# A change to a kernel

A Trainium2 kernel in Tile for eight cores. Each change is traced through the code before it is run; then its result is given, and at the end why.

## The inputs

From the reference program:

~~~python
kernel_name = 'mk_seq_postln_d1_jaxref_r4_e660eb'
~~~

The reference program's inputs, by name, type and shape, before any split over the cores:

~~~text
L0_attn_x: bfloat16 [4, 1024, 256]
L0_attn_norm_scale: bfloat16 [256]
L0_attn_w_in: bfloat16 [256, 1024]
L0_attn_conv_w: bfloat16 [4, 1, 512]
L0_attn_conv_b: bfloat16 [512]
L0_attn_A_log: bfloat16 [512, 16]
L0_attn_D: bfloat16 [512]
L0_attn_w_xproj: bfloat16 [512, 48]
L0_attn_w_dt: bfloat16 [16, 512]
L0_attn_b_dt: bfloat16 [512]
L0_attn_w_out: bfloat16 [512, 256]
L0_ffn_norm_weight: bfloat16 [256]
L0_ffn_router_w: bfloat16 [8, 256]
L0_ffn_sw1: bfloat16 [256, 1024]
L0_ffn_sb1: bfloat16 [1024]
L0_ffn_sw2: bfloat16 [1024, 256]
L0_ffn_sb2: bfloat16 [256]
L0_ffn_ew1: bfloat16 [8, 256, 1024]
L0_ffn_eb1: bfloat16 [8, 1024]
L0_ffn_ew2: bfloat16 [8, 1024, 256]
L0_ffn_eb2: bfloat16 [8, 256]
~~~

## The kernel

This version passes the check below.

~~~python
import contextlib
import concourse.tile as tile
import concourse.bass as bass
from concourse import mybir
from concourse.kernels.custom_comms.mesh import (
    tile_mesh_allgather_device,
    tile_mesh_alltoall_device,
)
BF = mybir.dt.bfloat16
F32 = mybir.dt.float32
FR = mybir.dt.float32r
A = mybir.AluOpType
F = mybir.ActivationFunctionType
AX = mybir.AxisListType
GROUPS = [list(range(8))]
T = 256
NCH = 4
NB = T // 128
EARLY = [8, 0, 1, 2, 3, 4]
LATE = [5, 6, 7]
EORDER = [8, 0, 1, 2, 3, 4, 5, 6, 7]
def input_shard_spec():
    return {
        "L0_attn_A_log": ("core_a", None),
        "L0_attn_D": ("core_a",),
        "L0_attn_b_dt": ("core_a",),
        "L0_attn_w_dt": (None, "core_a"),
    }
def kernel(tc, ins, outs):
    nc = tc.nc
    V, S, G, PE = nc.vector, nc.scalar, nc.gpsimd, nc.tensor
    P = lambda n: ins["L0_attn_" + n].ap()
    Q = lambda n: ins["L0_ffn_" + n].ap()
    out = outs[0]
    pid = nc.sync.partition_id()
    b = nc.sync.snap(pid % 4)
    h = nc.sync.snap(pid // 4)
    hoff = nc.sync.snap(h * 256)
    ooff = nc.sync.snap(256 - h * 256)
    with contextlib.ExitStack() as st:
        pool = lambda name, bufs, **k: st.enter_context(tc.tile_pool(name=name, bufs=bufs, **k))
        cst = pool("cst", 1)
        dram = pool("dram", 2, space=bass.MemoryType.DRAM)
        ps = pool("ps", 1, space=bass.MemoryType.PSUM)
        sb = pool("sb", 2)
        frcm = tc.tile_pool(name="frp", bufs=1)
        frp = frcm.__enter__()
        st.enter_context(tc.manual_schedule(engines={mybir.EngineType.Activation, mybir.EngineType.SP}))
        W = lambda shape: ps.tile(shape, F32, name="w", tag="w", bufs=5)
        dma = nc.sync.dma_start
        col = lambda ap: ap.rearrange("(k p) -> p k", p=128)
        x_sb = frp.tile([128, 8, 256], BF, name="x_sb")
        xv = P("x")[bass.ds(b, 1), :, :].rearrange("o (n p) d -> p (o n) d", p=128)
        dma(out=x_sb[:, 0:2, :], in_=xv[:, 0:2, :])
        w_in = P("w_in").rearrange("(k p) c -> p k c", p=128)
        win_sb = frp.tile([128, 2, 768], BF, name="win_sb")
        dma(out=win_sb[:, :, 0:256], in_=w_in[:, :, bass.ds(hoff, 256)])
        cw = P("conv_w").rearrange("k o c -> o k c")
        cwb = frp.tile([128, 4, 512], BF, name="cwb")
        dma(out=cwb[:, :, 0:256], in_=cw[:, :, bass.ds(hoff, 256)].broadcast_to([128, 4, 256]))
        dma(out=win_sb[:, :, 256:512], in_=w_in[:, :, bass.ds(ooff, 256)])
        dma(out=cwb[:, :, 256:512], in_=cw[:, :, bass.ds(ooff, 256)].broadcast_to([128, 4, 256]))
        ns_bf = frp.tile([128, 2], BF, name="ns_bf")
        dma(out=ns_bf[:], in_=col(P("norm_scale")))
        cb_bf = frp.tile([128, 4], BF, name="cb_bf")
        dma(out=cb_bf[:, 0:2], in_=col(P("conv_b")[bass.ds(hoff, 256)]))
        dma(out=cb_bf[:, 2:4], in_=col(P("conv_b")[bass.ds(ooff, 256)]))
        wx_bf = frp.tile([128, 4, 48], BF, name="wx_bf")
        wxp = P("w_xproj")
        dma(out=wx_bf[:, 0:2, :], in_=wxp[bass.ds(hoff, 256), :].rearrange("(k p) n -> p k n", p=128))
        dma(out=wx_bf[:, 2:4, :], in_=wxp[bass.ds(ooff, 256), :].rearrange("(k p) n -> p k n", p=128))
        wdt_bf = frp.tile([16, 256], BF, name="wdt_bf")
        dma(out=wdt_bf[:], in_=P("w_dt"))
        bdt_bf = frp.tile([128, 2], BF, name="bdt_bf")
        dma(out=bdt_bf[:], in_=col(P("b_dt")))
        alog_bf = frp.tile([128, 2, 16], BF, name="alog_bf")
        dma(out=alog_bf[:], in_=P("A_log").rearrange("(k p) n -> p k n", p=128))
        d_bf = frp.tile([128, 2], BF, name="d_bf")
        dma(out=d_bf[:], in_=col(P("D")))
        dma(out=win_sb[:, :, 512:768], in_=w_in[:, :, bass.ds(nc.sync.snap(hoff + 512), 256)])
        dma(out=x_sb[:, 2:8, :], in_=xv[:, 2:8, :])
        identf = cst.tile([128, 128], F32, name="identf")
        G.memset(identf[:], 1.0)
        G.affine_select(out=identf[:], in_=identf[:], compare_op=A.is_equal, fill=0.0, base=0, pattern=[[-1, 128]], channel_multiplier=1)
        ident = cst.tile([128, 128], FR, name="ident")
        V.tensor_copy(ident[:], identf[:])
        neghalf = cst.tile([128, 8], F32, name="neghalf")
        G.memset(neghalf[:], -0.5)
        iota8 = cst.tile([128, 8], F32, name="iota8")
        G.iota(iota8[:], pattern=[[1, 8]], base=0, channel_multiplier=0, allow_small_or_imprecise_dtypes=True)
        zero = cst.tile([128, 8], F32, name="zero")
        G.memset(zero[:], 0.0)
        def f32of(src, shape, name, eng=G, dt=F32):
            t = cst.tile(shape, dt, name=name)
            eng.tensor_copy(t[:], src[:])
            return t
        hnT = frp.tile([128, 2, 3 + 1024], FR, name="hnT")
        for k in range(2):
            G.tensor_copy(hnT[:, k, 0:3], zero[:, 0:3])
        ss = cst.tile([128, 8], F32, name="ss")
        rr = cst.tile([128, 8], F32, name="rr")
        ns = cst.tile([128, 2], F32, name="ns")
        V.tensor_copy(ns[:], ns_bf[:])
        def rms_stat(j0, j1):
            n = j1 - j0
            sq = frp.tile([128, n, 256], F32, name="sqf", bufs=1)
            V.tensor_tensor(sq[:], x_sb[:, j0:j1, :], x_sb[:, j0:j1, :], A.mult)
            V.reduce_sum(ss[:, j0:j1], sq[:], axis=AX.X)
            G.tensor_scalar(ss[:, j0:j1], ss[:, j0:j1], 1.0 / 256, 1e-5, A.mult, A.add)
            G.tensor_tensor(rr[:, j0:j1], ss[:, j0:j1], neghalf[:, 0:n], A.pow)
        def rms_apply(i, act):
            hn = frp.tile([128, 256], FR, name="hn", bufs=2)
            V.tensor_scalar(hn[:], x_sb[:, i, :], rr[:, i : i + 1], None, A.mult)
            pt = W([128, 2, 128])
            for k in range(2):
                PE.matmul(pt[:, k, :], hn[:, 128 * k : 128 * k + 128], ident[:], start=True, stop=True)
            for k in range(2):
                o = hnT[:, k, 3 + 128 * i : 3 + 128 * i + 128]
                if act:
                    S.activation(o, pt[:, k, :], F.Copy, scale=ns[:, k : k + 1])
                else:
                    V.tensor_scalar(o, pt[:, k, :], ns[:, k : k + 1], None, A.mult)
        rms_stat(0, 2)
        wk = frp.tile([128, 2, 4, 512], FR, name="wk")
        for hh in range(2):
            for k in range(2):
                sl = slice(256 * hh, 256 * hh + 256)
                for tp in range(2):
                    eng = V if k == 0 else G
                    tsl = slice(2 * tp, 2 * tp + 2)
                    eng.tensor_tensor(wk[:, k, tsl, sl], win_sb[:, k, None, sl].broadcast_to([128, 2, 256]), cwb[:, tsl, sl], A.mult)
        rms_apply(0, True)
        rms_apply(1, True)
        cb = f32of(cb_bf, [128, 4], "cb", V)
        wx = f32of(wx_bf, [128, 4, 48], "wx", V, dt=FR)
        wdt = f32of(wdt_bf, [16, 256], "wdt", V, dt=FR)
        bdt = f32of(bdt_bf, [128, 2], "bdt", V)
        an = cst.tile([128, 2, 16], F32, name="an")
        S.activation(an[:], alog_bf[:], F.Exp)
        V.tensor_scalar(an[:], an[:], -1.0, None, A.mult)
        df = f32of(d_bf, [128, 2], "df")
        diagD = cst.tile([128, 2, 128], FR, name="diagD")
        for k in range(2):
            G.tensor_scalar(diagD[:, k, :], identf[:], df[:, k : k + 1], 1.0, A.mult, A.mult)
        wres = frp.tile([128, 2, 256], FR, name="wres")
        G.tensor_copy(wres[:], win_sb[:, :, 512:768])
        carry = [[cst.tile([128, 16], F32, name=f"carry{p}{g}") for g in range(2)] for p in range(2)]
        L = {"w": {}}
        def load_expert(e, pl):
            t1 = pl.tile([128, 2, 1024], BF, name=f"w1_{e}", bufs=1)
            s1 = Q("sw1") if e == 8 else Q("ew1")[e]
            dma(out=t1[:], in_=s1.rearrange("(k p) n -> p k n", p=128))
            t2 = pl.tile([128, 8, 256], BF, name=f"w2_{e}", bufs=1)
            s2 = Q("sw2") if e == 8 else Q("ew2")[e]
            dma(out=t2[:], in_=s2.rearrange("(k p) n -> p k n", p=128))
            L["w"][e] = (t1, t2)
        ch = {j: {} for j in range(NCH)}
        def conv(j):
            c = ch[j]
            t0 = j * T
            xs = sb.tile([128, 2, T], FR, name="xs", bufs=3)
            xo = frp.tile([128, 2, T], FR, name="xo", bufs=3)
            for g in range(4):
                pc = W([128, T])
                i = 0
                for k in range(2):
                    for tap in range(4):
                        PE.matmul(pc[:], wk[:, k, tap, 128 * g : 128 * g + 128], hnT[:, k, t0 + tap : t0 + tap + T], start=i == 0, stop=i == 7)
                        i += 1
                S.activation((xs if g < 2 else xo)[:, g % 2, :], pc[:], F.Silu, bias=cb[:, g : g + 1])
            c["xs"], c["xo"] = xs, xo
        def convres(j):
            c = ch[j]
            t0 = j * T
            res = sb.tile([128, 2, T], F32, name="res", bufs=4)
            pc = W([128, 2, T])
            for g in range(2):
                for k in range(2):
                    PE.matmul(pc[:, g, :], wres[:, k, 128 * g : 128 * g + 128], hnT[:, k, t0 + 3 : t0 + 3 + T], start=k == 0, stop=k == 1)
            S.activation(res[:], pc[:], F.Silu)
            c["res"] = res
        def proj(j):
            c = ch[j]
            xg = lambda g: (c["xs"] if g < 2 else c["xo"])[:, g % 2, :]
            pp = W([48, T])
            for g in range(4):
                PE.matmul(pp[:], wx[:, g, :], xg(g), start=g == 0, stop=g == 3)
            pr = sb.tile([48, T], FR, name="pr", bufs=3)
            V.tensor_copy(pr[:], pp[:])
            pb = W([128, NB, 16])
            for tb in range(NB):
                for g in range(4):
                    PE.matmul(pb[:, tb, :], xg(g)[:, 128 * tb : 128 * tb + 128], wx[:, g, 16:32], start=g == 0, stop=g == 3)
            bT = sb.tile([128, NB, 16], F32, name="bT", bufs=4)
            V.tensor_copy(bT[:], pb[:])
            cd = dram.tile([16, T], F32, name="cd", bufs=4)
            dma(out=cd[:], in_=pr[32:48, :].bitcast(F32))
            c["pr"], c["bT"], c["cd"] = pr, bT, cd
        def delta(j):
            c = ch[j]
            pd = W([128, 2, T])
            for g in range(2):
                PE.matmul(pd[:, g, :], wdt[:, 128 * g : 128 * g + 128], c["pr"][0:16, :], start=True, stop=True)
            dl = sb.tile([128, 2, T], F32, name="dl", bufs=4)
            for g in range(2):
                S.activation(dl[:, g, :], pd[:, g, :], F.Softplus, bias=bdt[:, g : g + 1])
            c["dl"] = dl
        def ufront(j):
            c = ch[j]
            u = sb.tile([128, 2, T], FR, name="u", bufs=1)
            V.tensor_tensor(u[:], c["dl"][:], c["xs"][:].bitcast(F32), A.mult)
            uT = sb.tile([128, NB, 2, 128], FR, name="uT", bufs=2)
            pu = W([128, NB, 2, 128])
            for tb in range(NB):
                for g in range(2):
                    PE.matmul(pu[:, tb, g, :], u[:, g, 128 * tb : 128 * tb + 128], ident[:], start=True, stop=True)
            S.activation(uT[:], pu[:], F.Copy)
            c["uT"] = uT
        def mkdiag(j, n0):
            c = ch[j]
            r = []
            for tb in range(NB):
                dg = sb.tile([128, 4, 128], FR, name="dg", bufs=6)
                eng = V if j == 0 else G
                eng.tensor_tensor(dg[:], identf[:, None, :].broadcast_to([128, 4, 128]), c["bT"][:, tb, n0 : n0 + 4, None].broadcast_to([128, 4, 128]), A.mult)
                r.append(dg)
            c["dg", n0] = r
        def bcast(j, n0):
            t = sb.tile([128, 4, T], F32, name="cbc", bufs=3)
            dma(out=t[:], in_=ch[j]["cd"][n0 : n0 + 4, :][None].broadcast_to([128, 4, T]))
            ch[j]["cb", n0] = t
        NQ = 8 * NCH
        qd = lambda s: (s // 8, 4 * ((s % 8) // 2), s % 2)
        def q_exp(s):
            j, n0, g = qd(s)
            c = ch[j]
            for n in range(n0, n0 + 4):
                a = sb.tile([128, T], F32, name="a", bufs=10)
                S.activation(a[:], c["dl"][:, g, :], F.Exp, scale=an[:, g, n : n + 1])
                c["a", g, n] = a
        def q_ub(s):
            j, n0, g = qd(s)
            c = ch[j]
            if g == 0 and n0 == 0:
                c["y"] = ps.tile([128, 2, T], F32, name="y", tag="y", bufs=1)
                c["os"] = sb.tile([128, 8, 2, T // 8], FR, name="osend", bufs=1)
            ubs = []
            for m in range(2):
                ub = ps.tile([128, 2, T], F32, name="ub", tag="ub", bufs=2)
                for tb in range(NB):
                    PE.matmul(ub[:, :, 128 * tb : 128 * tb + 128], c["uT"][:, tb, g, :], c["dg", n0][tb][:, 2 * m : 2 * m + 2, :], start=True, stop=True)
                ubs.append(ub)
            c["ub"] = ubs
        def q_scan(s):
            j, n0, g = qd(s)
            c = ch[j]
            ht = sb.tile([128, 4, T], F32, name="ht", bufs=2)
            for n in range(4):
                init = 0.0 if j == 0 else carry[(j - 1) % 2][g][:, n0 + n : n0 + n + 1]
                V.tensor_tensor_scan(ht[:, n, :], c["a", g, n0 + n][:], c["ub"][n // 2][:, n % 2, :], init, A.mult, A.add)
            if j < NCH - 1:
                V.tensor_copy(carry[j % 2][g][:, n0 : n0 + 4], ht[:, :, T - 1])
            hc = sb.tile([128, 4, T], FR, name="hc", bufs=2)
            G.tensor_tensor(hc[:], ht[:], c["cb", n0][:], A.mult)
            c["hc", n0, g] = hc
        def q_sum(s):
            j, n0, g = qd(s)
            c = ch[j]
            if n0 == 0:
                PE.matmul(c["y"][:, g, :], diagD[:, g, :], c["xs"][:, g, :], start=g == 0, stop=False, skip_group_check=True)
            hc = c["hc", n0, g]
            for n in range(4):
                PE.matmul(c["y"][:, g, :], ident[:], hc[:, n, :], start=False, stop=n0 + n == 15, skip_group_check=True)
            if n0 == 12:
                V.tensor_tensor(
                    c["os"][:, :, g, :],
                    c["y"][:, g, :].rearrange("p (s i) -> p s i", s=8),
                    c["res"][:, g, :].rearrange("p (s i) -> p s i", s=8),
                    A.mult,
                )
                if g == 1:
                    recv = sb.tile([128, 2, 8, T // 8], FR, name="recv", bufs=1)
                    tile_mesh_alltoall_device(tc, recv[:], c["os"][:], "R p S g i -> S p g R i", replica_groups=GROUPS)
                    push_ffn(j, recv, s)
        def layernorm(src, dst, eps):
            lt = L["late"]
            stt = lt.tile([128, 6], F32, name="bst")
            V.bn_stats(stt[:], src[:])
            mv = lt.tile([128, 2], F32, name="bmv")
            V.bn_aggr(mv[:], stt[:])
            ve = lt.tile([128, 1], F32, name="bve")
            G.tensor_scalar(ve[:], mv[:, 1:2], 1.0, eps, A.mult, A.add)
            rs = lt.tile([128, 1], F32, name="brs")
            G.tensor_tensor(rs[:], ve[:], neghalf[:, 0:1], A.pow)
            V.tensor_scalar(dst[:], src[:], mv[:, 0:1], rs[:], A.subtract, A.mult)
        def ffn_a(s, j, recv):
            lt = L["late"]
            po = W([128, 256])
            rv = recv[:].rearrange("p g (h b) i -> p h g (b i)", h=2)
            for hh in range(2):
                for g in range(2):
                    PE.matmul(po[:], rv[:, hh, g, :], wout[:, 2 * hh + g, :], start=hh + g == 0, stop=hh + g == 2)
            y1 = lt.tile([128, 256], F32, name="y1")
            V.scalar_tensor_tensor(y1[:], x_own[:, j, :], 2.0, po[:], A.mult, A.add)
            x1 = lt.tile([128, 256], F32, name="x1")
            layernorm(y1, x1, 1e-5)
            sq = lt.tile([128, 256], F32, name="sq", bufs=1)
            V.tensor_tensor(sq[:], x1[:], x1[:], A.mult)
            sv = lt.tile([128, 1], F32, name="sv")
            V.reduce_sum(sv[:], sq[:], axis=AX.X)
            sv2 = lt.tile([128, 1], F32, name="sv2")
            G.tensor_scalar(sv2[:], sv[:], 1.0 / 256, 1e-8, A.mult, A.add)
            rs = lt.tile([128, 1], F32, name="rs2")
            G.tensor_tensor(rs[:], sv2[:], neghalf[:, 0:1], A.pow)
            nm = lt.tile([128, 256], FR, name="nm", bufs=1)
            V.tensor_scalar(nm[:], x1[:], rs[:], None, A.mult)
            s["nm"], s["x1"] = nm, x1
        def ffn_b(s):
            lt = L["late"]
            pt = W([128, 2, 128])
            for k in range(2):
                PE.matmul(pt[:, k, :], s["nm"][:, 128 * k : 128 * k + 128], ident[:], start=True, stop=True)
            nmr = lt.tile([128, 2, 128], FR, name="nmr", bufs=1)
            nmb = lt.tile([128, 2, 128], BF, name="nmb")
            for k in range(2):
                S.activation(nmr[:, k, :], pt[:, k, :], F.Copy, scale=nw[:, k : k + 1])
            G.tensor_copy(nmb[:], nmr[:].bitcast(F32))
            pl = W([128, 8])
            for k in range(2):
                PE.matmul(pl[:], nmr[:, k, :], rw[:, k, :], start=k == 0, stop=k == 1)
            lg = lt.tile([128, 8], F32, name="lg")
            V.tensor_scalar(lg[:], pl[:], -1.0, 85.0, A.mult, A.min)
            s["nmb"], s["lg"] = nmb, lg
        def ffn_c(s):
            lt = L["late"]
            ex = lt.tile([128, 8], F32, name="ex")
            S.activation(ex[:], s["lg"][:], F.Exp)
            pr1 = lt.tile([128, 8], F32, name="pr1")
            V.tensor_scalar(pr1[:], ex[:], 1.0, None, A.add)
            prb = lt.tile([128, 8], F32, name="prb")
            V.reciprocal(prb[:], pr1[:])
            m8 = lt.tile([128, 8], F32, name="m8")
            i8 = lt.tile([128, 8], mybir.dt.uint32, name="i8")
            V.max(m8[:], prb[:])
            V.max_index(i8[:], m8[:], prb[:])
            i8f = lt.tile([128, 2], F32, name="i8f")
            V.tensor_copy(i8f[:], i8[:, 0:2])
            dn = lt.tile([128, 1], F32, name="dn")
            V.tensor_scalar(dn[:], m8[:, 0:1], m8[:, 1:2], 1e-6, A.add, A.add)
            rd = lt.tile([128, 1], F32, name="rd")
            V.reciprocal(rd[:], dn[:])
            mk = lt.tile([128, 8], F32, name="mk")
            V.tensor_scalar(mk[:], iota8[:], i8f[:, 0:1], None, A.is_equal)
            mk2 = lt.tile([128, 8], F32, name="mk2")
            V.scalar_tensor_tensor(mk2[:], iota8[:], i8f[:, 1:2], mk[:], A.is_equal, A.add)
            wg = lt.tile([128, 9], F32, name="wg")
            V.scalar_tensor_tensor(wg[:, 0:8], prb[:], rd[:], mk2[:], A.mult, A.mult)
            V.memset(wg[:, 8:9], 1.0)
            wgr = lt.tile([128, 10], FR, name="wgr")
            V.tensor_copy(wgr[:, 0:9], wg[:])
            pw = W([9, 128])
            PE.matmul(pw[:], wgr[:, 0:9], ident[:], start=True, stop=True)
            wT = lt.tile([9, 128], BF, name="wT")
            V.tensor_copy(wT[:], pw[:])
            pb2 = W([128, 256])
            PE.matmul(pb2[:], wT[:], b2_bf[:], start=True, stop=True)
            acc = lt.tile([128, 256], F32, name="acc", bufs=2)
            V.tensor_tensor(acc[:], s["x1"][:], pb2[:], A.add)
            s["wg"], s["acc"] = wg, acc
        def ffn_e1(s, e):
            nmb = s["nmb"]
            w1 = L["w"][e][0]
            hT = L["late"].tile([128, 8, 128], BF, name="hT", bufs=2)
            be = 0 if e == 8 else 1 + e
            for m0 in range(0, 8, 4):
                ph = W([128, 4, 128])
                for m in range(m0, m0 + 4):
                    for k in range(2):
                        PE.matmul(ph[:, m - m0, :], w1[:, k, 128 * m : 128 * m + 128], nmb[:, k, :], start=k == 0, stop=k == 1)
                for m in range(m0, m0 + 4):
                    if m == 7:
                        V.tensor_scalar(hT[:, m, :], ph[:, m - m0, :], b1[:, be, m : m + 1], 0.0, A.add, A.max)
                    else:
                        S.activation(hT[:, m, :], ph[:, m - m0, :], F.Relu, bias=b1[:, be, m : m + 1])
            s["hT", e] = hT
        def ffn_e2(s, e):
            hT = s["hT", e]
            w2 = L["w"][e][1]
            po = W([128, 256])
            for m in range(8):
                PE.matmul(po[:], hT[:, m, :], w2[:, m, :], start=m == 0, stop=m == 7)
            acc2 = L["late"].tile([128, 256], F32, name="acc", bufs=2)
            V.scalar_tensor_tensor(acc2[:], po[:], s["wg"][:, e : e + 1], s["acc"][:], A.mult, A.add)
            s["acc"] = acc2
        def ffn_end(s, j):
            lt = L["late"]
            ob = lt.tile([128, 256], BF, name="ob")
            layernorm(s["acc"], ob, 1e-5)
            every = lt.tile([128, 8, 256], BF, name="every", bufs=1)
            tile_mesh_allgather_device(tc, every[:], ob[:], "R P F -> S P R F", replica_groups=GROUPS)
            i = T // 8
            for bb in range(4):
                dma(out=out[bb, T * j : T * j + T, :].rearrange("(r i) d -> i r d", r=8), in_=every[i * bb : i * bb + i, :, :])
        fifo = []
        def drain(now, maxn):
            n = 0
            while fifo and fifo[0][0] <= now and n < maxn:
                n += fifo.pop(0)[1]() or 0
        def push_ffn(j, recv, now):
            s = {}
            f = lambda t, fn, cost: fifo.append((t, lambda: (fn(), cost)[1]))
            f(now + 2, lambda: ffn_a(s, j, recv), 0)
            f(now + 3, lambda: ffn_b(s), 0)
            f(now + 4, lambda: ffn_c(s), 0)
            for i, e in enumerate(EORDER):
                def step(e=e, i=i):
                    ffn_e1(s, e)
                    if i:
                        ffn_e2(s, EORDER[i - 1])
                f(now + 4, step, 1)
            f(now + 4, lambda: ffn_e2(s, EORDER[-1]), 0)
            f(now + 4, lambda: ffn_end(s, j), 0)
        def late_loads():
            nonlocal x_own, wout, nw, rw, b1, b2_bf
            wout_bf = frp.tile([128, 4, 256], BF, name="wout_bf")
            dma(out=wout_bf[:], in_=P("w_out").rearrange("(k p) d -> p k d", p=128))
            x_own = cst.tile([128, NCH, 256], BF, name="x_own")
            for bb in range(4):
                dma(
                    out=x_own[32 * bb : 32 * bb + 32, :, :],
                    in_=P("x")[bb].rearrange("(j r i) d -> r i j d", j=NCH, r=8)[bass.ds(pid, 1)].rearrange("o i j d -> (o i) j d"),
                )
            nw_bf = frp.tile([128, 2], BF, name="nw_bf")
            dma(out=nw_bf[:], in_=col(Q("norm_weight")))
            rw_bf = frp.tile([128, 2, 8], BF, name="rw_bf")
            for k in range(2):
                dma(out=rw_bf[:, k, :], in_=Q("router_w")[:, 128 * k : 128 * k + 128].rearrange("e p -> p e"))
            b1_bf = frp.tile([128, 9, 8], BF, name="b1_bf")
            dma(out=b1_bf[:, 0, :], in_=Q("sb1").rearrange("(m p) -> p m", p=128))
            for e in range(8):
                dma(out=b1_bf[:, 1 + e, :], in_=Q("eb1")[e].rearrange("(m p) -> p m", p=128))
            b2_bf = cst.tile([9, 256], BF, name="b2_bf")
            dma(out=b2_bf[0:8, :], in_=Q("eb2"))
            dma(out=b2_bf[8:9, :], in_=Q("sb2")[None, :])
            wout = f32of(wout_bf, [128, 4, 256], "wout", dt=FR)
            nw = f32of(nw_bf, [128, 2], "nw")
            rw = f32of(rw_bf, [128, 2, 8], "rw", dt=FR)
            b1 = f32of(b1_bf, [128, 9, 8], "b1")
        x_own = wout = nw = rw = b1 = b2_bf = None
        conv(0)
        proj(0)
        convres(0)
        delta(0)
        ufront(0)
        mkdiag(0, 0)
        for n0 in (0, 4):
            bcast(0, n0)
        mkdiag(0, 4)
        q_ub(0)
        q_exp(0)
        q_exp(1)
        rms_stat(2, 8)
        for i in range(2, 8):
            rms_apply(i, False)
        late_loads()
        def phase_b():
            for j in range(1, NCH):
                conv(j)
                convres(j)
            for j in range(1, NCH):
                proj(j)
                delta(j)
            ufront(1)
            frcm.__exit__(None, None, None)
            L["late"] = st.enter_context(tc.tile_pool(name="late", bufs=2, reuse_waits="tile"))
        for s in range(NQ):
            j, n0, g = qd(s)
            if s + 2 < NQ:
                j2, n2, g2 = qd(s + 2)
                if g2 == 0 and n2 >= 4 or (g2 == 0 and n2 == 0):
                    if (j2, n2) not in ((0, 0), (0, 4)):
                        bcast(j2, n2)
                        mkdiag(j2, n2)
                q_exp(s + 2)
            q_scan(s)
            if s + 1 < NQ:
                q_ub(s + 1)
            if s >= 1:
                q_sum(s - 1)
            if s == 1:
                phase_b()
            if s >= 8 and s % 8 == 3 and j + 1 < NCH:
                ufront(j + 1)
            if 1 <= s <= 6:
                load_expert(EARLY[s - 1], cst)
            if 7 <= s <= 9:
                load_expert(LATE[s - 7], L["late"])
            drain(s, 2 if len(fifo) > 8 else 1)
        q_sum(NQ - 1)
        drain(10000, 10000)
~~~

## The check

Each version is built for the chip and then run in the instruction-level simulator with its race detector on. The run must end, and the outputs must be finite and agree with the reference within bounds. A version can fail by a data race, a semaphore race, a deadlock, NaN or inf, wrong values, a read of memory that it has not written, or a refusal by the build. The simulator fills memory that was never written with NaN and refuses most reads of bytes that still belong to an earlier tile. Tile gives a tile its slot at its first write; tiles of one tag take their slots in the order in which the code first writes them, while other ready work may be reordered; a deadlock over slots is found when the kernel is built.

## Change 1, to the kernel above

~~~diff
--- before.py
+++ after.py
@@ -16,8 +16,8 @@
 T = 256
 NCH = 4
 NB = T // 128
-EARLY = [8, 0, 1, 2, 3, 4]
-LATE = [5, 6, 7]
+EARLY = [8, 0, 1, 2, 3]
+LATE = [4, 5, 6, 7]
 EORDER = [8, 0, 1, 2, 3, 4, 5, 6, 7]
 def input_shard_spec():
     return {
@@ -52,6 +52,8 @@
         x_sb = frp.tile([128, 8, 256], BF, name="x_sb")
         xv = P("x")[bass.ds(b, 1), :, :].rearrange("o (n p) d -> p (o n) d", p=128)
         dma(out=x_sb[:, 0:2, :], in_=xv[:, 0:2, :])
+        ns_bf = frp.tile([128, 2], BF, name="ns_bf")
+        dma(out=ns_bf[:], in_=col(P("norm_scale")))
         w_in = P("w_in").rearrange("(k p) c -> p k c", p=128)
         win_sb = frp.tile([128, 2, 768], BF, name="win_sb")
         dma(out=win_sb[:, :, 0:256], in_=w_in[:, :, bass.ds(hoff, 256)])
@@ -60,8 +62,6 @@
         dma(out=cwb[:, :, 0:256], in_=cw[:, :, bass.ds(hoff, 256)].broadcast_to([128, 4, 256]))
         dma(out=win_sb[:, :, 256:512], in_=w_in[:, :, bass.ds(ooff, 256)])
         dma(out=cwb[:, :, 256:512], in_=cw[:, :, bass.ds(ooff, 256)].broadcast_to([128, 4, 256]))
-        ns_bf = frp.tile([128, 2], BF, name="ns_bf")
-        dma(out=ns_bf[:], in_=col(P("norm_scale")))
         cb_bf = frp.tile([128, 4], BF, name="cb_bf")
         dma(out=cb_bf[:, 0:2], in_=col(P("conv_b")[bass.ds(hoff, 256)]))
         dma(out=cb_bf[:, 2:4], in_=col(P("conv_b")[bass.ds(ooff, 256)]))
@@ -77,8 +77,8 @@
         dma(out=alog_bf[:], in_=P("A_log").rearrange("(k p) n -> p k n", p=128))
         d_bf = frp.tile([128, 2], BF, name="d_bf")
         dma(out=d_bf[:], in_=col(P("D")))
+        dma(out=x_sb[:, 2:8, :], in_=xv[:, 2:8, :])
         dma(out=win_sb[:, :, 512:768], in_=w_in[:, :, bass.ds(nc.sync.snap(hoff + 512), 256)])
-        dma(out=x_sb[:, 2:8, :], in_=xv[:, 2:8, :])
         identf = cst.tile([128, 128], F32, name="identf")
         G.memset(identf[:], 1.0)
         G.affine_select(out=identf[:], in_=identf[:], compare_op=A.is_equal, fill=0.0, base=0, pattern=[[-1, 128]], channel_multiplier=1)
@@ -103,34 +103,43 @@
         V.tensor_copy(ns[:], ns_bf[:])
         def rms_stat(j0, j1):
             n = j1 - j0
-            sq = frp.tile([128, n, 256], F32, name="sqf", bufs=1)
-            V.tensor_tensor(sq[:], x_sb[:, j0:j1, :], x_sb[:, j0:j1, :], A.mult)
-            V.reduce_sum(ss[:, j0:j1], sq[:], axis=AX.X)
+            for i in range(j0, j1):
+                junk = frp.tile([128, 256], BF, name="junk", bufs=2)
+                S.activation(junk[:], x_sb[:, i, :], F.Square, accum_out=ss[:, i : i + 1])
             G.tensor_scalar(ss[:, j0:j1], ss[:, j0:j1], 1.0 / 256, 1e-5, A.mult, A.add)
             G.tensor_tensor(rr[:, j0:j1], ss[:, j0:j1], neghalf[:, 0:n], A.pow)
-        def rms_apply(i, act):
-            hn = frp.tile([128, 256], FR, name="hn", bufs=2)
-            V.tensor_scalar(hn[:], x_sb[:, i, :], rr[:, i : i + 1], None, A.mult)
-            pt = W([128, 2, 128])
-            for k in range(2):
-                PE.matmul(pt[:, k, :], hn[:, 128 * k : 128 * k + 128], ident[:], start=True, stop=True)
-            for k in range(2):
-                o = hnT[:, k, 3 + 128 * i : 3 + 128 * i + 128]
-                if act:
-                    S.activation(o, pt[:, k, :], F.Copy, scale=ns[:, k : k + 1])
-                else:
-                    V.tensor_scalar(o, pt[:, k, :], ns[:, k : k + 1], None, A.mult)
+        def rms_apply(i0, heng, eeng):
+            pt = W([128, 2, 256])
+            for i in range(2):
+                hn = frp.tile([128, 256], FR, name="hn", bufs=2)
+                heng.tensor_scalar(hn[:], x_sb[:, i0 + i, :], rr[:, i0 + i : i0 + i + 1], 1.0, A.mult, A.mult)
+                for k in range(2):
+                    PE.matmul(pt[:, k, 128 * i : 128 * i + 128], hn[:, 128 * k : 128 * k + 128], ident[:], start=True, stop=True)
+            o = hnT[:, :, 3 + 128 * i0 : 3 + 128 * i0 + 256]
+            if eeng is S:
+                S.activation(o, pt[:], F.Copy)
+            else:
+                eeng.tensor_copy(o, pt[:])
         rms_stat(0, 2)
         wk = frp.tile([128, 2, 4, 512], FR, name="wk")
-        for hh in range(2):
-            for k in range(2):
-                sl = slice(256 * hh, 256 * hh + 256)
-                for tp in range(2):
-                    eng = V if k == 0 else G
-                    tsl = slice(2 * tp, 2 * tp + 2)
-                    eng.tensor_tensor(wk[:, k, tsl, sl], win_sb[:, k, None, sl].broadcast_to([128, 2, 256]), cwb[:, tsl, sl], A.mult)
-        rms_apply(0, True)
-        rms_apply(1, True)
+        def build_wk(hh, k, tp, eng):
+            sl = slice(256 * hh, 256 * hh + 256)
+            tsl = slice(2 * tp, 2 * tp + 2)
+            eng.tensor_tensor(wk[:, k, tsl, sl], wns[:, k, None, sl].broadcast_to([128, 2, 256]), cwb[:, tsl, sl], A.mult)
+        wns = frp.tile([128, 2, 512], F32, name="wns")
+        for k in range(2):
+            V.tensor_scalar(wns[:, k, 0:256], win_sb[:, k, 0:256], ns[:, k : k + 1], None, A.mult)
+        build_wk(0, 0, 0, V)
+        rms_apply(0, V, S)
+        build_wk(0, 1, 0, G)
+        build_wk(0, 0, 1, V)
+        build_wk(0, 1, 1, V)
+        for k in range(2):
+            V.tensor_scalar(wns[:, k, 256:512], win_sb[:, k, 256:512], ns[:, k : k + 1], None, A.mult)
+        build_wk(1, 0, 0, V)
+        build_wk(1, 1, 0, G)
+        build_wk(1, 0, 1, V)
+        build_wk(1, 1, 1, G)
         cb = f32of(cb_bf, [128, 4], "cb", V)
         wx = f32of(wx_bf, [128, 4, 48], "wx", V, dt=FR)
         wdt = f32of(wdt_bf, [16, 256], "wdt", V, dt=FR)
@@ -143,7 +152,8 @@
         for k in range(2):
             G.tensor_scalar(diagD[:, k, :], identf[:], df[:, k : k + 1], 1.0, A.mult, A.mult)
         wres = frp.tile([128, 2, 256], FR, name="wres")
-        G.tensor_copy(wres[:], win_sb[:, :, 512:768])
+        for k in range(2):
+            G.tensor_scalar(wres[:, k, :], win_sb[:, k, 512:768], ns[:, k : k + 1], 1.0, A.mult, A.mult)
         carry = [[cst.tile([128, 16], F32, name=f"carry{p}{g}") for g in range(2)] for p in range(2)]
         L = {"w": {}}
         def load_expert(e, pl):
@@ -158,8 +168,8 @@
         def conv(j):
             c = ch[j]
             t0 = j * T
-            xs = sb.tile([128, 2, T], FR, name="xs", bufs=3)
-            xo = frp.tile([128, 2, T], FR, name="xo", bufs=3)
+            xs = sb.tile([128, 2, T], FR, name="xs", bufs=2)
+            xo = frp.tile([128, 2, T], FR, name="xo", bufs=1)
             for g in range(4):
                 pc = W([128, T])
                 i = 0
@@ -172,7 +182,7 @@
         def convres(j):
             c = ch[j]
             t0 = j * T
-            res = sb.tile([128, 2, T], F32, name="res", bufs=4)
+            res = sb.tile([128, 2, T], F32, name="res", bufs=2)
             pc = W([128, 2, T])
             for g in range(2):
                 for k in range(2):
@@ -185,13 +195,13 @@
             pp = W([48, T])
             for g in range(4):
                 PE.matmul(pp[:], wx[:, g, :], xg(g), start=g == 0, stop=g == 3)
-            pr = sb.tile([48, T], FR, name="pr", bufs=3)
+            pr = sb.tile([48, T], FR, name="pr", bufs=2)
             V.tensor_copy(pr[:], pp[:])
             pb = W([128, NB, 16])
             for tb in range(NB):
                 for g in range(4):
                     PE.matmul(pb[:, tb, :], xg(g)[:, 128 * tb : 128 * tb + 128], wx[:, g, 16:32], start=g == 0, stop=g == 3)
-            bT = sb.tile([128, NB, 16], F32, name="bT", bufs=4)
+            bT = sb.tile([128, NB, 16], F32, name="bT", bufs=2)
             V.tensor_copy(bT[:], pb[:])
             cd = dram.tile([16, T], F32, name="cd", bufs=4)
             dma(out=cd[:], in_=pr[32:48, :].bitcast(F32))
@@ -201,7 +211,7 @@
             pd = W([128, 2, T])
             for g in range(2):
                 PE.matmul(pd[:, g, :], wdt[:, 128 * g : 128 * g + 128], c["pr"][0:16, :], start=True, stop=True)
-            dl = sb.tile([128, 2, T], F32, name="dl", bufs=4)
+            dl = sb.tile([128, 2, T], F32, name="dl", bufs=2)
             for g in range(2):
                 S.activation(dl[:, g, :], pd[:, g, :], F.Softplus, bias=bdt[:, g : g + 1])
             c["dl"] = dl
@@ -214,14 +224,17 @@
             for tb in range(NB):
                 for g in range(2):
                     PE.matmul(pu[:, tb, g, :], u[:, g, 128 * tb : 128 * tb + 128], ident[:], start=True, stop=True)
-            S.activation(uT[:], pu[:], F.Copy)
+            if j:
+                S.activation(uT[:], pu[:], F.Copy)
+            else:
+                V.tensor_copy(uT[:], pu[:])
             c["uT"] = uT
         def mkdiag(j, n0):
             c = ch[j]
             r = []
             for tb in range(NB):
                 dg = sb.tile([128, 4, 128], FR, name="dg", bufs=6)
-                eng = V if j == 0 else G
+                eng = V if j == 0 and n0 == 0 else G
                 eng.tensor_tensor(dg[:], identf[:, None, :].broadcast_to([128, 4, 128]), c["bT"][:, tb, n0 : n0 + 4, None].broadcast_to([128, 4, 128]), A.mult)
                 r.append(dg)
             c["dg", n0] = r
@@ -235,7 +248,7 @@
             j, n0, g = qd(s)
             c = ch[j]
             for n in range(n0, n0 + 4):
-                a = sb.tile([128, T], F32, name="a", bufs=10)
+                a = sb.tile([128, T], F32, name="a", bufs=16)
                 S.activation(a[:], c["dl"][:, g, :], F.Exp, scale=an[:, g, n : n + 1])
                 c["a", g, n] = a
         def q_ub(s):
@@ -283,7 +296,7 @@
                     tile_mesh_alltoall_device(tc, recv[:], c["os"][:], "R p S g i -> S p g R i", replica_groups=GROUPS)
                     push_ffn(j, recv, s)
         def layernorm(src, dst, eps):
-            lt = L["late"]
+            lt = sb
             stt = lt.tile([128, 6], F32, name="bst")
             V.bn_stats(stt[:], src[:])
             mv = lt.tile([128, 2], F32, name="bmv")
@@ -294,7 +307,7 @@
             G.tensor_tensor(rs[:], ve[:], neghalf[:, 0:1], A.pow)
             V.tensor_scalar(dst[:], src[:], mv[:, 0:1], rs[:], A.subtract, A.mult)
         def ffn_a(s, j, recv):
-            lt = L["late"]
+            lt = sb
             po = W([128, 256])
             rv = recv[:].rearrange("p g (h b) i -> p h g (b i)", h=2)
             for hh in range(2):
@@ -316,7 +329,7 @@
             V.tensor_scalar(nm[:], x1[:], rs[:], None, A.mult)
             s["nm"], s["x1"] = nm, x1
         def ffn_b(s):
-            lt = L["late"]
+            lt = sb
             pt = W([128, 2, 128])
             for k in range(2):
                 PE.matmul(pt[:, k, :], s["nm"][:, 128 * k : 128 * k + 128], ident[:], start=True, stop=True)
@@ -332,7 +345,7 @@
             V.tensor_scalar(lg[:], pl[:], -1.0, 85.0, A.mult, A.min)
             s["nmb"], s["lg"] = nmb, lg
         def ffn_c(s):
-            lt = L["late"]
+            lt = sb
             ex = lt.tile([128, 8], F32, name="ex")
             S.activation(ex[:], s["lg"][:], F.Exp)
             pr1 = lt.tile([128, 8], F32, name="pr1")
@@ -370,18 +383,22 @@
         def ffn_e1(s, e):
             nmb = s["nmb"]
             w1 = L["w"][e][0]
-            hT = L["late"].tile([128, 8, 128], BF, name="hT", bufs=2)
-            be = 0 if e == 8 else 1 + e
+            s["ph", e] = []
             for m0 in range(0, 8, 4):
                 ph = W([128, 4, 128])
                 for m in range(m0, m0 + 4):
                     for k in range(2):
                         PE.matmul(ph[:, m - m0, :], w1[:, k, 128 * m : 128 * m + 128], nmb[:, k, :], start=k == 0, stop=k == 1)
-                for m in range(m0, m0 + 4):
-                    if m == 7:
-                        V.tensor_scalar(hT[:, m, :], ph[:, m - m0, :], b1[:, be, m : m + 1], 0.0, A.add, A.max)
-                    else:
-                        S.activation(hT[:, m, :], ph[:, m - m0, :], F.Relu, bias=b1[:, be, m : m + 1])
+                s["ph", e].append(ph)
+        def ffn_relu(s, e, nd):
+            hT = sb.tile([128, 8, 128], BF, name="hT", bufs=2)
+            be = 0 if e == 8 else 1 + e
+            for m in range(8):
+                p = s["ph", e][m // 4][:, m % 4, :]
+                if m % 4 >= 4 - (nd + 1 - m // 4) // 2:
+                    V.tensor_scalar(hT[:, m, :], p, b1[:, be, m : m + 1], 0.0, A.add, A.max)
+                else:
+                    S.activation(hT[:, m, :], p, F.Relu, bias=b1[:, be, m : m + 1])
             s["hT", e] = hT
         def ffn_e2(s, e):
             hT = s["hT", e]
@@ -389,37 +406,36 @@
             po = W([128, 256])
             for m in range(8):
                 PE.matmul(po[:], hT[:, m, :], w2[:, m, :], start=m == 0, stop=m == 7)
-            acc2 = L["late"].tile([128, 256], F32, name="acc", bufs=2)
-            V.scalar_tensor_tensor(acc2[:], po[:], s["wg"][:, e : e + 1], s["acc"][:], A.mult, A.add)
-            s["acc"] = acc2
+            V.scalar_tensor_tensor(s["acc"][:], po[:], s["wg"][:, e : e + 1], s["acc"][:], A.mult, A.add)
         def ffn_end(s, j):
-            lt = L["late"]
+            lt = sb
             ob = lt.tile([128, 256], BF, name="ob")
             layernorm(s["acc"], ob, 1e-5)
             every = lt.tile([128, 8, 256], BF, name="every", bufs=1)
             tile_mesh_allgather_device(tc, every[:], ob[:], "R P F -> S P R F", replica_groups=GROUPS)
+            s["every"] = every
+        def ffn_out(s, j):
             i = T // 8
             for bb in range(4):
-                dma(out=out[bb, T * j : T * j + T, :].rearrange("(r i) d -> i r d", r=8), in_=every[i * bb : i * bb + i, :, :])
+                dma(out=out[bb, T * j : T * j + T, :].rearrange("(r i) d -> i r d", r=8), in_=s["every"][i * bb : i * bb + i, :, :])
+        chain = []
         fifo = []
-        def drain(now, maxn):
-            n = 0
-            while fifo and fifo[0][0] <= now and n < maxn:
-                n += fifo.pop(0)[1]() or 0
+        def run_chain(now):
+            while chain and chain[0][0] <= now:
+                chain.pop(0)[1]()
         def push_ffn(j, recv, now):
             s = {}
-            f = lambda t, fn, cost: fifo.append((t, lambda: (fn(), cost)[1]))
-            f(now + 2, lambda: ffn_a(s, j, recv), 0)
-            f(now + 3, lambda: ffn_b(s), 0)
-            f(now + 4, lambda: ffn_c(s), 0)
+            f = lambda t, fn: chain.append((now + t, fn))
+            f(2, lambda: ffn_a(s, j, recv))
+            f(4, lambda: ffn_b(s))
+            f(5, lambda: ffn_c(s))
             for i, e in enumerate(EORDER):
-                def step(e=e, i=i):
-                    ffn_e1(s, e)
-                    if i:
-                        ffn_e2(s, EORDER[i - 1])
-                f(now + 4, step, 1)
-            f(now + 4, lambda: ffn_e2(s, EORDER[-1]), 0)
-            f(now + 4, lambda: ffn_end(s, j), 0)
+                fifo.append((now + 6, s, e, EORDER[i - 1] if i else None, j))
+        def fin(s, j, now):
+            ffn_e2(s, EORDER[-1])
+            ffn_end(s, j)
+            chain.append((now + 3, lambda: ffn_out(s, j)))
+            chain.sort(key=lambda c: c[0])
         def late_loads():
             nonlocal x_own, wout, nw, rw, b1, b2_bf
             wout_bf = frp.tile([128, 4, 256], BF, name="wout_bf")
@@ -449,52 +465,76 @@
         x_own = wout = nw = rw = b1 = b2_bf = None
         conv(0)
         proj(0)
-        convres(0)
         delta(0)
+        rms_stat(2, 8)
+        q_exp(0)
         ufront(0)
         mkdiag(0, 0)
-        for n0 in (0, 4):
-            bcast(0, n0)
+        bcast(0, 0)
         mkdiag(0, 4)
         q_ub(0)
-        q_exp(0)
         q_exp(1)
-        rms_stat(2, 8)
-        for i in range(2, 8):
-            rms_apply(i, False)
+        q_exp(2)
+        bcast(0, 4)
+        for i in (2, 4, 6):
+            rms_apply(i, G, V)
         late_loads()
-        def phase_b():
-            for j in range(1, NCH):
-                conv(j)
-                convres(j)
-            for j in range(1, NCH):
-                proj(j)
-                delta(j)
-            ufront(1)
-            frcm.__exit__(None, None, None)
-            L["late"] = st.enter_context(tc.tile_pool(name="late", bufs=2, reuse_waits="tile"))
+        def phase_b(j):
+            conv(j)
+            if j == 1:
+                convres(0)
+            convres(j)
+            proj(j)
+            delta(j)
+        PB = {3: 1, 8: 2, 13: 3}
         for s in range(NQ):
             j, n0, g = qd(s)
+            run_chain(s)
+            steps = []
+            if fifo and fifo[0][0] <= s:
+                steps.append(fifo.pop(0))
+                ffn_e1(steps[0][1], steps[0][2])
             if s + 2 < NQ:
                 j2, n2, g2 = qd(s + 2)
-                if g2 == 0 and n2 >= 4 or (g2 == 0 and n2 == 0):
-                    if (j2, n2) not in ((0, 0), (0, 4)):
-                        bcast(j2, n2)
-                        mkdiag(j2, n2)
-                q_exp(s + 2)
+                if g2 == 0 and (j2, n2) not in ((0, 0), (0, 4)):
+                    bcast(j2, n2)
+                    mkdiag(j2, n2)
+            if s + 3 < NQ:
+                q_exp(s + 3)
+            for _, fs, e, pe, fj in steps:
+                ffn_relu(fs, e, 2)
             q_scan(s)
             if s + 1 < NQ:
                 q_ub(s + 1)
             if s >= 1:
                 q_sum(s - 1)
-            if s == 1:
-                phase_b()
-            if s >= 8 and s % 8 == 3 and j + 1 < NCH:
+            for _, fs, e, pe, fj in steps:
+                if pe is not None:
+                    ffn_e2(fs, pe)
+                if e == EORDER[-1]:
+                    fin(fs, fj, s)
+            if s in PB:
+                phase_b(PB[s])
+                if PB[s] == 3:
+                    frcm.__exit__(None, None, None)
+                    L["late"] = st.enter_context(tc.tile_pool(name="late", bufs=1, reuse_waits="tile"))
+                    for e in LATE:
+                        load_expert(e, L["late"])
+            if s == 0:
+                for e in EARLY:
+                    load_expert(e, cst)
+            if s % 8 == 5 and j + 1 < NCH:
                 ufront(j + 1)
-            if 1 <= s <= 6:
-                load_expert(EARLY[s - 1], cst)
-            if 7 <= s <= 9:
-                load_expert(LATE[s - 7], L["late"])
-            drain(s, 2 if len(fifo) > 8 else 1)
         q_sum(NQ - 1)
-        drain(10000, 10000)
+        now = NQ
+        while fifo or chain:
+            run_chain(now)
+            if fifo and fifo[0][0] <= now:
+                _, fs, e, pe, fj = fifo.pop(0)
+                ffn_e1(fs, e)
+                ffn_relu(fs, e, 4)
+                if pe is not None:
+                    ffn_e2(fs, pe)
+                if e == EORDER[-1]:
+                    fin(fs, fj, now)
+            now += 1
~~~

### Trace

1. Diff in order.
- EARLY shrinks to five experts; LATE becomes 4 to 7.
- `ns_bf` load moves earlier; the `x_sb` tail and `w_in` residual loads swap.
- `rms_stat` uses ACT Square with `accum_out` into `ss`; `junk` is new.
- `rms_apply` handles two blocks in one `pt`, without `ns`. `wns` and `wres` now carry `ns`.
- bufs change: xs 3→2, xo 3→1, res 4→2, pr 3→2, bT 4→2, dl 4→2, a 10→16.
- `uT` evacuation and `dg` engines change.
- FFN tiles move from the late pool to `sb`; expert ReLU is split out; `acc` is updated in place; output DMAs are delayed.
- The main loop has `chain`, `fifo`, PB = {3: 1, 8: 2, 13: 3}, and `q_exp(s + 3)`.

2. Norm scale: does it still reach every consumer once? `hnT[:, k, ...]` holds channel 128k+p on partition p. `win_sb` is `(k p) c -> p k c`, the same index, so `wns[:, k]` times `ns[:, k]` matches. `build_wk` reads `wns`; `wres` multiplies by `ns[:, k : k + 1]`. `hnT` feeds only `conv` and `convres`. Columns 0:256 of `wns` are written before `build_wk(0, ...)`, and 256:512 before `build_wk(1, ...)`. All eight (hh, k, tp) combinations occur. The algebra holds.

3. `rms_stat`: `ss` has no initial fill. The activation's accumulator output is written to each fp32 column i before G reads it; ranges 0:2 and 2:8 cover all eight. The Trainium skill's ScalarE activation page describes an accumulator output that adds fp32 results along the free dimension; whether it starts clean is not printed, which leaves a small risk. `junk` is bf16, but the sum is taken from fp32 results.

4. `rms_apply`: `pt` is 2·256·4 = 2048 B, one bank. Four matmuls each use start=True on disjoint 128-column regions. Each start clears the bank's bits but not its data, and none accumulates later, so all four survive. G takes only SBUF operands (`x_sb`, `rr`, `hn`); evacuation is on S or V. i0 = 0, 2, 4, 6 writes columns 3..1026. `conv(0)` reads at most column 258, written by i0 = 0.

5. Slots, first trips. At s=3 `phase_b(1)` takes the second xs, pr, bT and dl slots. `convres(0)` then writes `res(0)`, first read by `q_sum(6)` at s=7. `q_exp(8)` runs at s=5, after `delta(1)`. `ufront(1)` at s=5 precedes `q_ub(8)` at s=7.

6. Middle trip, s=8, reusing j=0 slots. `q_exp(7)`, the last `dl(0)` read, ran at s=4. `mkdiag(0, 12)` ran at s=4. `xs(0)` was last read by `q_sum(1)` at s=2. `res(0)` is last read by `q_sum(7)` at s=8, placed before `phase_b(2)`. With xo bufs=1, `proj(1)` reads it at s=3, before `conv(2)`. These close.

7. s=13, reusing j=1 slots. The last `q_exp` on `dl(1)` is `q_exp(15)` at s=12, and `mkdiag(1, 12)` is at s=12. `xs(1)` was last read by `q_sum(9)` at s=10. But `res(3)` needs `res(1)`'s slot, and `res(1)` is read by `q_sum(14)` at s=15 and `q_sum(15)` at s=16, later in program order.

8. Does that close a cycle? Activation is held in program order, so its silu for `res(3)` blocks `delta(3)`, `uT(2)`, `q_exp(17)` and later ReLUs. `q_sum(15)` needs `hc(15)`, hence `a(15)` (`q_exp(15)`, s=12), the cbc tile of (1,12) (SP, s=12), `dg` of (1,12) (G, s=12), `uT(1)` (s=5) and `ub(15)`. No blocked ACT instruction is among them. `os(1)` waits for alltoall 0 and `y(1)` is already owned. The cycle does not close through data.

9. Could the W tag close it? While ACT is held, W tiles wait: `pc` of res(3), `pd(3)`, `pu(2)`, and two `ph` at s=14, five in all; then `po` at s=14 must wait. `q_sum` and `q_ub` use tags y and ub, not W. PE and V are outside `manual_schedule`, so ready `q_sum` work can pass unready matmuls. `pp` and `pb` of `proj(3)` are evacuated by V and released. The result is a stall, not a deadlock on these lines.

10. Does SP join? After `phase_b(3)`, SP loads LATE into space of the closed frp. Those bytes need the reads of `xo(3)` and `hnT` finished: `xo(3)` is written by silus before `res(3)` and read by PE in `proj(3)`; the `convres(3)` matmuls need one W slot. Neither needs the blocked silu. `reuse_waits="tile"` orders the reuse.

11. Other rings. `a`: `q_exp(s+3)` reuses quad s-1's four of 16, scanned in the previous trip. `dg`: three pairs; (0,12) at s=4 reuses (0,0), whose last reader `q_ub(1)` was at s=0. `cbc` likewise has three. `uT(3)` at s=21 reuses `uT(1)`, last read by `q_ub(15)` at s=14.

12. FFN queue. j=0 is pushed with now=7: a at 9, b at 11, c at 12, experts s=13..21. j=1 (now=15): experts 22..30. j=2 (now=23): c at 28, experts 31..39. j=3 (now=31): c at 36. `acc(2)` at 28 reuses `acc(0)`, finished at 21; `acc(3)` at 36 reuses `acc(1)`, finished at 30. `nmb` and `wg` follow the same spacing. Expert 4 is used at s=18, loaded at s=13. `hT`: the third tile follows `ffn_e2` of the first. `every(1)` at 30 follows `ffn_out(0)` at 24. The tail loop drains both lists, with chain times 33, 33, 35, 36 in order.

13. `ffn_relu`: nd=2 gives V m=3 and 7; nd=4 gives V m%4≥2. All eight m are written. ACT and DVE share a bank, but Tile orders same-bank pairs of a tile.

14. Space per partition. sb: about 80.3 KiB front plus 20.9 KiB FFN. cst: 40 KiB experts plus 11.3 KiB. frp: x 4, win 3, cwb 4, hnT 8, junk 1, hn 2, wk 16, wns 4, wres 2, xo 2, wout_bf 2, small 1.3, about 49.3 KiB. The total is near 201.7 KiB. The Trainium skill's SBUF page gives about 208 KiB usable. The margin is about 6 KiB, and late needs 32 KiB inside frp's 49.

15. Weighing: no step yields a certain fault. The riskiest new access is the write of `res(3)` into `res(1)`'s slot; it closes because `q_exp(15)` stands at s=12, ahead of the blocked silu, so `q_sum(15)` can release it. A slot deadlock at build remains the main doubt, followed by space. The forecast is a pass.

Verdict before the run: it passes the check (chance of passing: 68 in 100).

### Result

The version passed the check.

## Why change 1 passed

A near version deadlocked:

~~~text
concourse.bass_interp.DeadlockException: Deadlock detected!
Tile wg_2332 (needed by I-2334, InstMemset from kernel.py::371) is waiting for a slot of tag 'wg' (without tag= or offset=, a tile's tag is its name) of pool 'sb' (bufs=2); all of that tag's slots are held by wg_1007, wg_1684.
Tile acc_1765 (needed by I-1766, InstTensorScalarPtr from kernel.py::410) is waiting for a slot of tag 'acc' (without tag= or offset=, a tile's tag is its name) of pool 'sb' (bufs=2); all of that tag's slots are held by acc_1662, acc_1695.
[cut]
~~~

From that version to this one:

~~~diff
--- before.py
+++ after.py
@@ -407,7 +407,5 @@
             for m in range(8):
                 PE.matmul(po[:], hT[:, m, :], w2[:, m, :], start=m == 0, stop=m == 7)
-            acc2 = sb.tile([128, 256], F32, name="acc", bufs=2)
-            V.scalar_tensor_tensor(acc2[:], po[:], s["wg"][:, e : e + 1], s["acc"][:], A.mult, A.add)
-            s["acc"] = acc2
+            V.scalar_tensor_tensor(s["acc"][:], po[:], s["wg"][:, e : e + 1], s["acc"][:], A.mult, A.add)
         def ffn_end(s, j):
             lt = sb
~~~

The easiest place to break is the overlap of two FFN chains on tag `acc`, which has `bufs=2`. For j=0, `push_ffn` runs with now=7 and the nine experts run at s=13 to 21. For j=1, now=15, so `ffn_c` runs at s=20 and writes its first `acc` while j=0 still has accumulations to do. Its own experts run only from s=22.

The passing code updates in place: `V.scalar_tensor_tensor(s["acc"][:], po[:], ..., s["acc"][:], A.mult, A.add)`. Each chain holds one slot, and two suffice: `acc` of j=2 is written at s=28 after j=0 ended at 21, and that of j=3 at 36 after j=1 ended at 30.

The near version took `acc2 = sb.tile(... name="acc", bufs=2)` at every expert. The new tile needs a slot while its instruction still reads the old one, and j=1's tile holds the other. The message shows this: `acc_1765` waits, with `acc_1662` (likely j=0) and `acc_1695` (likely j=1) holding both. `wg_2332`, likely j=2's, follows: `wg_1007` and `wg_1684` cannot be released while the experts are stuck.

The rule comes from the message and the code: a first write waits until a slot of its tag is free, and here the release lay behind that same write.

The trace in hindsight. The forecast was right. Step 12 decided it for `acc`: two slots, j=0 finished at 21, j=2 starting at 28, j=1 finished at 30, j=3 at 36. It left out that j=1's `ffn_c` falls at s=20, inside j=0's experts, so it never said why the in-place update matters. Step 15 ranked `res(3)` as the riskiest write instead, a slot wait that steps 7 to 9 had already followed and closed.

Step 3 left open whether the accumulator starts clean, and step 9 leaned on PE and V work passing unready matmuls. The pass settles the first for the simulator, and the build the second, along with the space doubt of step 14; the chip is not run.

To carry over. When chains of work from successive chunks overlap and share a tag, count the live tiles at the trip where the next chain writes its first one. An accumulator renewed at every step needs a spare slot beyond one per live chain, while one updated in place does not.
